# Selective-scan mixer, routed experts, cross attention and FP8 feed-forward layer

A Trainium2 kernel in Tile, and a series of changes to it. Each change is traced through the code, then its result is given.

The scan loop walks 64 entries of `SL` (two token halves, two chunk pairs, 16 states); Activation computes the decay, Pool the input products, Vector and Pool the output products, and PE sums them in PSUM. Side work is written as generators, `fill` and `values`, which the loop advances step by step; both use the pool `ps1`, whose tag `ps` has a single slot. `prep_v` stores products of the context and the value and output weights to `vw_d` in DRAM, and later phases route tokens to experts slot by slot, then run attention and the FP8 feed-forward per token tile. Inside `tc.manual_schedule` the listed engines follow the order of the code. Semaphores between engines, and the release of a slot after its last recorded reader, are generated from the recorded accesses.

## The inputs

The reference program's inputs, by name, type and shape:

~~~text
x: float32 [4, 256, 256]
ctx_1024: float32 [4, 64, 128]
L0_attn_ln_in_w: float32 [256]
L0_attn_in_proj_w: float32 [1024, 256]
L0_attn_conv_w: float32 [512, 4]
L0_attn_conv_b: float32 [512]
L0_attn_x_proj_w: float32 [160, 512]
L0_attn_dt_ln_w: float32 [128]
L0_attn_b_ln_w: float32 [16]
L0_attn_c_ln_w: float32 [16]
L0_attn_dt_proj_w: float32 [512, 128]
L0_attn_dt_proj_b: float32 [512]
L0_attn_A_log: float32 [512, 16]
L0_attn_D_param: float32 [512]
L0_attn_out_proj_w: float32 [256, 512]
L0_attn_ln_ff_w: float32 [256]
L0_attn_router_w: float32 [8, 256]
L0_attn_w1: float32 [8, 704, 256]
L0_attn_w3: float32 [8, 704, 256]
L0_attn_w2: float32 [8, 256, 704]
L0_xattn_Wq: float32 [256, 2048]
L0_xattn_Wk: float32 [128, 2048]
L0_xattn_Wv: float32 [128, 2048]
L0_xattn_Wo: float32 [2048, 256]
L0_xattn_gq: float32 [128]
L0_xattn_gk: float32 [128]
L0_ffn_w_gate: float32 [704, 256]
L0_ffn_w_up: float32 [704, 256]
L0_ffn_w_down: float32 [256, 704]
L0_ffn_up_reorder_index: int32 [256]
L0_ffn_down_reorder_index: int32 [704]
~~~

## The kernel

This version passes the check below. Parts that the changes do not touch are left out, as marked.

~~~python
import itertools
import math
from contextlib import ExitStack
import concourse.bass as bass
import concourse.tile as tile
from concourse import mybir
from concourse.masks import make_identity
from concourse._compat import with_exitstack
F32 = mybir.dt.float32
I32 = mybir.dt.int32
AF = mybir.ActivationFunctionType
ALU = mybir.AluOpType
AX = mybir.AxisListType
PSUM = bass.MemoryType.PSUM
P = 128
B, L, D = 4, 256, 256
T = B * L
NT = T // P
KD = D // P
DI, N, R, KC = 512, 16, 128, 4
NC = DI // P
E, I = 8, 704
H, HD, S, CD = 16, 128, 64, 128
GH = 4
HALF = 512
HI = I // 2
ICH = [(o, min(P, I - o)) for o in range(0, I, P)]
NI = len(ICH)
NSLOT = (2 * T + E * (P - 1)) // P
EPS_M, EPS_A, EPS_LN = 1e-6, 1e-5, 1e-5
FP8_MAX = 448.0
_COLS = [
# ... lines 33 to 35 left out
COL = {}
# ... lines 37 to 40 left out
NCOL = _o
# ... lines 42 to 49 left out
):
    nc = tc.nc
    mult, add, sub = ALU.mult, ALU.add, ALU.subtract
    def rsqrt_mean(o, ss, n, eps):
        nc.vector.tensor_scalar(o, ss, 1.0 / n, eps, mult, add)
        nc.vector.reciprocal(o, o)
        nc.scalar.activation(o, o, AF.Sqrt)
    def layernorm(buf, t, pool):
        st = pool.tile([P, 6], F32, tag="ln_st", name="ln_st", bufs=2)
        mv = pool.tile([P, 2], F32, tag="ln_mv", name="ln_mv", bufs=2)
        rs = pool.tile([P, 1], F32, tag="ln_rs", name="ln_rs", bufs=2)
        nc.vector.bn_stats(st, buf[:, t, :])
        nc.vector.bn_aggr(mv, st)
        rsqrt_mean(rs, mv[:, 1:2], 1, EPS_LN)
        nc.vector.tensor_scalar(buf[:, t, :], buf[:, t, :], mv[:, 0:1], rs, sub, mult)
    def round_fp8(o, q, m):
        nc.vector.tensor_single_scalar(
            m.bitcast(I32), q.bitcast(I32), 0x7F800000, op=ALU.bitwise_and
        )
        nc.vector.tensor_scalar(m, m, 2.0**-6, 1.5 * 2.0**20, ALU.max, mult)
        nc.gpsimd.tensor_tensor(q, q, m, add)
        nc.gpsimd.tensor_tensor(o, q, m, sub)
    def fp8_scale(sc, rsc, amax):
        nc.vector.tensor_scalar_mul(sc, amax, 1.0 / FP8_MAX)
        nc.vector.reciprocal(rsc, sc)
    const = ctx.enter_context(tc.tile_pool(name="const", bufs=1))
    x_sb = const.tile([P, NT, D], F32, name="x_sb")
# ... lines 77 to 82 left out
    pk = const.tile([P, NCOL], F32, name="pk")
    nc.scalar.dma_start(pk, pack)
    def col(name):
        o, w = COL[name]
        return pk[:, o : o + w]
    idx_up = const.tile([P, KD], I32, name="idx_up")
    nc.scalar.dma_start(idx_up, up_idx)
    idx_dn = const.tile([P, NI], I32, name="idx_dn")
    nc.scalar.dma_start(idx_dn, dn_idx)
    rtr = const.tile([P, KD, E], F32, name="rtr")
    nc.scalar.dma_start(rtr, routerT.rearrange("(k p) e -> p k e", p=P))
    ident = const.tile([P, P], F32, name="ident")
    make_identity(nc, ident)
    identb = const.tile([P, P], mybir.dt.bfloat16, name="identb")
    nc.vector.tensor_copy(identb, ident)
    ones = const.tile([P, P], F32, name="ones")
    nc.gpsimd.memset(ones, 1.0)
    onesb = const.tile([P, P], mybir.dt.bfloat16, name="onesb")
    nc.gpsimd.memset(onesb, 1.0)
    low = const.tile([P, E, E], F32, name="low")
# ... lines 103 to 107 left out
    a_neg = const.tile([P, NC * N], F32, name="a_neg")
    gqk = const.tile([P, 1], F32, name="gqk")
    nc.vector.tensor_tensor(gqk, col("gq"), col("gk"), mult)
    mask_up = const.tile([P, D], F32, name="mask_up")
    cnt_up = const.tile([P, KD], F32, name="cnt_up")
    cnt_dn = const.tile([P, NI], F32, name="cnt_dn")
    sel2 = const.tile([P, 2, NT, E], F32, name="sel2")
    g2 = const.tile([P, 2, NT], F32, name="g2")
    place = const.tile([P, 2, 2, NT], F32, name="place")
    thr = const.tile([P, E], F32, name="thr")
# ... lines 118 to 120 left out
    num = const.tile([P, P], F32, name="num")
    nc.gpsimd.iota(num, pattern=[[1, P]], base=0, channel_multiplier=0, allow_small_or_imprecise_dtypes=True)
    me = const.tile([P, 1], F32, name="me")
    nc.gpsimd.iota(me, pattern=[[1, 1]], base=0, channel_multiplier=1, allow_small_or_imprecise_dtypes=True)
    upto = const.tile([P, E, E], F32, name="upto")
# ... lines 126 to 130 left out
    before = const.tile([P, P], mybir.dt.bfloat16, name="before")
# ... lines 132 to 136 left out
    picks = const.tile([P, NT, E], mybir.dt.bfloat16, name="picks")
    pre = const.tile([P, NT + 1, E], mybir.dt.bfloat16, name="pre")
    nc.gpsimd.memset(pre[:, 0, :], 0.0)
    total = const.tile([P, E], F32, name="total")
    es_i = const.tile([P, NSLOT], I32, name="es_i")
    tok_i = const.tile([P, NSLOT], I32, name="tok_i")
    yrow_i = const.tile([P, 2, NT], I32, name="yrow_i")
    BF16 = mybir.dt.bfloat16
    HT = NT // 2
    HB = B // 2
    W = R + 2 * N
    dram = ctx.enter_context(tc.tile_pool(name="dram", bufs=1, space=bass.MemoryType.DRAM))
    b_d = dram.tile([2, 2 * N, HALF], F32, name="b_d")
    vw_d = dram.tile([B, P, H // 2, D], F32, name="vw_d")
    flat_d = dram.tile([T, D], F32, name="flat_d")
    ys_d = dram.tile([NSLOT * P, D], F32, name="ys_d")
    mctx = ctx.enter_context(ExitStack())
    mb = mctx.enter_context(tc.tile_pool(name="mb", bufs=1))
    h0ctx = ctx.enter_context(ExitStack())
    h0p = h0ctx.enter_context(tc.tile_pool(name="h0p", bufs=1, side="right"))
    hp = (h0p, mb)
    zs = [mb.tile([P, NC, HALF], F32, name=f"zs{h}") for h in range(2)]
    xc = [hp[h].tile([P, NC, HALF], F32, name=f"xc{h}") for h in range(2)]
    dt = [hp[h].tile([P, NC, HALF], F32, name=f"dt{h}") for h in range(2)]
    dtx = [hp[h].tile([P, NC, HALF], F32, name=f"dtx{h}") for h in range(2)]
    bc3 = mb.tile([3 * 2 * N, T], BF16, name="bc3")
    sel = mb.tile([3 * 2 * N, N, P], BF16, name="sel")
    opT = mb.tile([P, NC, D], F32, name="opT")
    qctx = ctx.enter_context(ExitStack())
    psy = qctx.enter_context(tc.tile_pool(name="psy", bufs=1, space=PSUM))
    psc = qctx.enter_context(tc.tile_pool(name="psc", bufs=1, space=PSUM))
    ps1 = qctx.enter_context(tc.tile_pool(name="ps1", bufs=1, space=PSUM))
    pctx = ctx.enter_context(ExitStack())
    a1 = pctx.enter_context(tc.tile_pool(name="a1", bufs=1, side="right"))
    ipT = a1.tile([P, KD, 2 * DI], F32, name="ipT")
    for k in range(KD):
        nc.sync.dma_start(ipT[:, k, :], in_projT[k * P : (k + 1) * P, :])
    xpT = a1.tile([P, NC, W], F32, name="xpT")
    dpT = a1.tile([P, DI], F32, name="dpT")
# ... lines 176 to 178 left out
    taps = a1.tile([P, NC * KC, P], F32, name="taps")
    def norm_in(h):
        ts = range(h * HT, (h + 1) * HT)
        hn = a1.tile([P, HT, D], F32, tag=f"hn{h}", name=f"hn{h}")
        ss = a1.tile([P, HT], F32, tag=f"ss{h}", name=f"ss{h}")
        for i, t in enumerate(ts):
            nc.scalar.activation(hn[:, i, :], x_sb[:, t, :], AF.Square, accum_out=ss[:, i : i + 1])
        rsqrt_mean(ss, ss, D, EPS_M)
        for i, t in enumerate(ts):
            nc.vector.tensor_scalar_mul(hn[:, i, :], x_sb[:, t, :], ss[:, i : i + 1])
        return hn
    def in_part(h, hn, bank):
        hsT = a1.tile([P, KD, HALF], F32, tag="hsT", name="hsT")
# ... lines 192 to 199 left out
        xpad = a1.tile([P, NC, HB, L + KC - 1], F32, tag="xpad", name="xpad")
# ... lines 201 to 213 left out
    def conv_part(h, xpad, ps, early):
        cw, cb = col("conv_w"), col("conv_b")
        acc = a1.tile([P, 2, HB, L], F32, tag="conv", name="conv") if early else None
        for c in (2, 3, 0, 1):
# ... lines 218 to 224 left out
            else:
                v = ps.tile([P, HALF], F32, tag="ps", name="p_cv")
# ... lines 227 to 240 left out
    def z_part(h, hsT, ps):
        for c in range(NC):
            pt = ps.tile([P, HALF], F32, tag="ps", name="p_z")
            for k in range(KD):
                nc.tensor.matmul(
                    pt, ipT[:, k, (NC + c) * P : (NC + c + 1) * P], hsT[:, k, :], start=(k == 0), stop=(k == KD - 1)
                )
            yield
            nc.scalar.copy(zs[h][:, c, :], pt)
    def dt_part(h, hsT, ps, early):
        cs = slice(h * HALF, (h + 1) * HALF)
        G = W // N
        sq = a1.tile([P, HT, W], F32, tag="sp_u", name="sq")
        xdb = a1.tile([P, HT, W], F32, tag="hn0", name="xdb")
        s10 = a1.tile([P, HT, G], F32, tag="s10", name="s10")
        s1 = a1.tile([P, HT], F32, tag="s1", name="s1")
        for i2 in range(HT // 2):
            pt = ps.tile([P, HALF], F32, tag="ps", name="p_xp")
# ... lines 259 to 290 left out
        dtT = a1.tile([P, HALF], F32, tag="dtT", name="dtT")
        bt = a1.tile([n2, HALF], F32, tag="bt", name="bt")
        rest = a1.tile([n2, HALF], F32, tag="rest", name="rest")
        part = a1.tile([n2, HALF], BF16, tag="part", name="part")
        pt = ps.tile([P, HALF], F32, tag="ps", name="p_dtT")
# ... lines 296 to 299 left out
        pt = ps.tile([P, HALF], F32, tag="ps", name="p_bcT")
# ... lines 301 to 314 left out
        u = a1.tile([P, NC, HALF], F32, tag="sp_u", name="sp_u")
# ... lines 316 to 318 left out
        if early:
            pts = []
            for c in range(NC):
                pt = ps.tile([P, HALF], F32, tag="ps", name="p_dt")
# ... lines 323 to 341 left out
        for c in range(NC):
            pt = ps.tile([P, HALF], F32, tag="ps", name="p_dt")
# ... lines 344 to 367 left out
    def last_of_dt(h, chunks):
        for c in chunks:
            nc.gpsimd.tensor_tensor(dt[h][:, c, :], dt[h][:, c, :], dtx[h][:, c, :], add)
            nc.gpsimd.tensor_tensor(dtx[h][:, c, :], dt[h][:, c, :], xc[h][:, c, :], mult)
            yield
    def out_part(h, ps, ob, chunks):
        if chunks[0] == 0:
            res[h] = ob.tile([P, HT, D], F32, tag="res", name=f"res{h}")
        for i in range(HT):
            t = h * HT + i
            pt = ps.tile([P, HALF], F32, tag="ps", name="p_op")
            for c in chunks:
                nc.tensor.matmul(
                    pt[:, 0:D], zs[h][:, c, i * P : (i + 1) * P], opT[:, c, :],
                    start=(c == chunks[0]), stop=(c == chunks[-1]),
                )
            yield
            o = res[h][:, i, :]
            nc.vector.tensor_tensor(o, pt[:, 0:D], x_sb[:, t, :] if chunks[0] == 0 else o, add)
    def after_scan(h, ps, ob, late):
        fn = ob.tile([P, HT, D], F32, tag="fn", name="fn")
        ss = ob.tile([P, HT], F32, tag="o_ss", name="o_ss")
# ... lines 390 to 400 left out
        flatT = ob.tile([P, KD, HALF], F32, tag="flatT", name="flatT")
        for k in range(KD):
            pt = ps.tile([P, HALF], F32, tag="ps", name="p_flT")
# ... lines 404 to 411 left out
        pl = ps.tile([P, HALF], F32, tag="ps", name="p_rt")
# ... lines 413 to 420 left out
        pr = ob.tile([P, HT, E], F32, tag="prob", name="prob")
        st = ob.tile([P, HT], F32, tag="rt_st", name="rt_st")
# ... lines 423 to 435 left out
        gt = ob.tile(full, BF16, tag="rt_gt", name="rt_gt")
        eq = ob.tile(full, BF16, tag="rt_eq", name="rt_eq")
# ... lines 438 to 441 left out
        rank = ob.tile([P, HT, E], F32, tag="rank", name="rank")
# ... lines 443 to 447 left out
        pc = ps.tile([P, HALF], F32, tag="ps", name="p_cum")
# ... lines 449 to 458 left out
        both = ob.tile([P, 2, HT, E], F32, tag="both", name="both")
        pf = ob.tile([P, 2, HT], F32, tag="pf", name="pf")
        pi = ob.tile([P, 2, 2, HT], I32, tag="pi", name="pi")
# ... lines 462 to 474 left out
    SL = [(h, c0, n) for h in range(2) for c0 in range(0, NC, 2) for n in range(N)]
    two = [P, 2, HALF]
    ET = mybir.EngineType
    def run(g):
        for _ in g:
            pass
    with tc.tile_pool(name="psp", bufs=4, space=PSUM) as psp:
        warm = a1.tile([P, 1], F32, name="warm")
# ... lines 483 to 486 left out
        hsT, xpad = in_part(0, hn0, lambda n: psp.tile([P, HALF], F32, tag="ps", name=n))
# ... lines 488 to 490 left out
        def bank(n):
            pool, tag = next(ring)
            return pool.tile([P, HALF], F32, tag=tag, name=n)
# ... lines 494 to 500 left out
    sp = mctx.enter_context(tc.tile_pool(name="sp", bufs=2))
    pda_ctx = ctx.enter_context(ExitStack())
    pda = pda_ctx.enter_context(tc.tile_pool(name="pda", bufs=1, space=PSUM))
    das = [pda.tile([P, 2, HB, L], F32, tag=f"da{j}", name=f"da{j}") for j in range(2)]
# ... lines 505 to 507 left out
    M = len(SL) // 2
    def by_pool(i):
        return i % 4 == 1 and i < N if i < M else i % 3 == 1
    def load_b(i):
        h, c0, n = SL[i]
        bBs[i] = sp.tile([P, HALF], F32, tag="bB", name="bB", bufs=3)
        nc.sync.dma_start(bBs[i], b_d[h, n : n + 1, :].to_broadcast([P, HALF]))
        if by_pool(i):
            cBs[i] = sp.tile([P, HALF], F32, tag="cB", name="cB", bufs=2)
            nc.sync.dma_start(cBs[i], b_d[h, N + n : N + n + 1, :].to_broadcast([P, HALF]))
    def decay(i):
        h, c0, n = SL[i]
        for j in range(2):
            c = c0 + j
            nc.scalar.activation(
                das[i % 2][:, j, :, 1:], dt[h][:, c, :].rearrange("p (b l) -> p b l", l=L)[:, :, 1:], AF.Exp,
                scale=a_neg[:, c * N + n : c * N + n + 1],
            )
    def inp(i):
        h, c0, n = SL[i]
        dbxs[i] = sp.tile([P, 2, HALF], F32, tag="dbx", name="dbx", bufs=3)
        nc.gpsimd.tensor_tensor(
            dbxs[i], dtx[h][:, c0 : c0 + 2, :], bBs.pop(i).unsqueeze(1).to_broadcast(two), mult
        )
    def cmat(i):
        while i < len(SL) and by_pool(i):
            i += 1
        if i < len(SL):
            h, c0, n = SL[i]
            pcs[i] = psc.tile([P, HALF], F32, tag="pc", name="pC")
            nc.tensor.matmul(pcs[i], sel[:, n, :], bc3[:, h * HALF : (h + 1) * HALF], start=True, stop=True)
    def finish(i, last):
        h, c0, n = SL[i]
        for j in range(2):
            c = c0 + j
            yd = sp.tile([P, HALF], F32, tag="yd", name="yd", bufs=2)
            nc.vector.scalar_tensor_tensor(yd, xc[h][:, c, :], col("d_par")[:, c : c + 1], ys[i][j], mult, add)
            eng = nc.vector if last else nc.gpsimd
            eng.tensor_tensor(zs[h][:, c, :], zs[h][:, c, :], yd, mult)
    def silu_z(h):
        nc.scalar.activation(zs[h], zs[h], AF.Silu)
    def load_w2(e):
        nf = I // P
        nc.sync.dma_start(w2r[:, 0:nf, e, :], w2T[e, 0 : nf * P, :].rearrange("(k p) d -> p k d", p=P))
        nc.sync.dma_start(w2r[0 : I - nf * P, nf, e, :], w2T[e, nf * P : I, :])
    def late_half():
        tail = last_of_dt(0, range(2, NC))
        for _ in conv_part(1, xpad, ps1, False):
            next(tail, None)
            yield
        yield from dt_part(1, hsT, ps1, False)
    GQ = 4
    def prep_v(vp, ps):
        cT = vp.tile([P, B * S], F32, name="cT_v")
        nc.sync.dma_start(cT, ctxT)
        ws = {}
        def load(q):
            if q < H // GQ:
                wt = vp.tile([P, HALF], F32, tag="wv_t", name="wv_t", bufs=2)
                nc.sync.dma_start(wt, wv[:, q * HALF : (q + 1) * HALF])
                w2 = vp.tile([P, GQ, D], F32, tag="wo_t", name="wo_t", bufs=2)
                nc.sync.dma_start(w2, wo[q * HALF : (q + 1) * HALF, :].rearrange("(h p) d -> p h d", p=P))
                ws[q] = wt, w2
        load(0)
        load(1)
        yield
        for q in range(H // GQ):
            wt, w2 = ws.pop(q)
            vT = vp.tile([P, GQ, B * S], F32, tag="vT", name="vT")
            for j in range(0, GQ, 2):
                pt = ps.tile([P, HALF], F32, tag="ps", name="p_vT")
# ... lines 579 to 583 left out
                yield
                nc.scalar.copy(vT[:, j : j + 2, :].rearrange("p h s -> p (h s)"), pt)
                yield
            for j in range(GQ // 2):
                for b2 in range(B // 2):
                    pt = ps.tile([P, HALF], F32, tag="ps", name="p_vw")
# ... lines 590 to 597 left out
                    yield
                    st = vp.tile([P, 2, D], F32, tag="vw_st", name="vw_st", bufs=2)
                    nc.scalar.copy(st.rearrange("p b d -> p (b d)"), pt)
                    nc.sync.dma_start(
                        vw_d[2 * b2 : 2 * b2 + 2, :, q * (GQ // 2) + j, :].rearrange("b p d -> p b d"), st
                    )
                    yield
            load(q + 2)
    fill = late_half()
    values = iter(())
    with_values = range(M + 16, M + 28)
    res, hcs = {}, {}
    for i in range(3):
        load_b(i)
    def ysum(i):
        h, c0, n = SL[i]
        ys[i] = ys[i - 1] if n else [psy.tile([P, HALF], F32, tag=f"y{j}", name=f"py{j}") for j in range(2)]
        hc = hcs.pop(i)
        for j in range(2):
            nc.tensor.matmul(ys[i][j], ident, hc[:, j, :], start=(n == 0), stop=(n == N - 1))
    with tc.manual_schedule(engines={ET.PE, ET.DVE, ET.Activation, ET.Pool}):
# ... lines 619 to 622 left out
        for i, (h, c0, n) in enumerate(SL):
            hs = sp.tile([P, 2 * HALF], F32, tag="hs", name="hs", bufs=3)
            hcs[i] = sp.tile([P, 2, HALF], F32, tag="hc", name="hc", bufs=3)
# ... lines 626 to 628 left out
            )
            if n == 1 and i > N:
                finish(i - 2, False)
            hv = hs.rearrange("p (c t) -> p c t", c=2)
            if not by_pool(i):
                nc.vector.tensor_tensor(hcs[i], hv, pcs.pop(i).unsqueeze(1).to_broadcast(two), mult)
            if i == M - 2:
                run(fill)
                fill = last_of_dt(1, range(2, NC))
            if i == M + 2:
                pctx.close()
                h0ctx.close()
                moew = ctx.enter_context(ExitStack())
                mw = moew.enter_context(tc.tile_pool(name="mw", bufs=1, side="right"))
                w2r = mw.tile([P, NI, E, D], F32, name="w2r")
                octx = ctx.enter_context(ExitStack())
                ob = octx.enter_context(tc.tile_pool(name="ob", bufs=1, side="right"))
                vctx = ctx.enter_context(ExitStack())
                vp = vctx.enter_context(tc.tile_pool(name="vp", bufs=1, side="right"))
                values = prep_v(vp, ps1)
                next(values)
            if i + 3 < len(SL):
                load_b(i + 3)
            if i in with_values:
                if i > with_values[0]:
                    next(values)
                next(values)
            elif i == with_values[-1] + 1:
                next(values)
            if i + 1 < len(SL):
                decay(i + 1)
            if i in with_values:
                next(values)
            if i + 2 < len(SL):
                inp(i + 2)
            if by_pool(i):
                nc.gpsimd.tensor_tensor(hcs[i], hv, cBs.pop(i).unsqueeze(1).to_broadcast(two), mult)
            else:
                cmat(i + 1)
            if i > 0:
                ysum(i - 1)
            if i == M + 2:
                fill = itertools.chain(fill, out_part(0, ps1, ob, range(NC)), after_scan(0, ps1, ob, False))
            if i == with_values[-1] + 1:
                assert next(values, None) is None
                assert next(fill, 0) == 0
                fill = itertools.chain(fill, out_part(1, ps1, ob, range(2)))
            if i in with_values:
                next(values)
            else:
                next(fill, None)
                if i in (M + 10, M + 15):
                    next(fill, None)
            if i > M + 2 and i % 3 == 0 and (i - M - 3) // 3 < E:
                load_w2((i - M - 3) // 3)
            if i == 3:
                silu_z(0)
            if i == M + 3:
                silu_z(1)
        run(fill)
        vctx.close()
        ysum(len(SL) - 1)
# ... lines 691 to 693 left out
    m_d = dram.tile([B, P, KD, H, S], F32, name="m_d")
    wgu_d = dram.tile([2, P, KD, 2, I], BF16, name="wgu_d")
    wdn_d = dram.tile([2, P, NI, D], BF16, name="wdn_d")
    sgu_d = dram.tile([2, I], F32, name="sgu_d")
    sdn_d = dram.tile([D], F32, name="sdn_d")
    def prep_k(kv, ps):
        cT = kv.tile([P, B * S], F32, name="cT")
        nc.scalar.dma_start(cT, ctxT)
        wts = {}
        def load_k(q):
            if q < H // GQ:
                wts[q] = kv.tile([P, HALF], F32, tag="wkv", name="wk_t", bufs=1)
                nc.scalar.dma_start(wts[q], wk[:, q * HALF : (q + 1) * HALF])
        def load_q(q):
            t = kv.tile([P, KD, HALF], F32, tag="wq_t", name="wq_t", bufs=1)
            nc.scalar.dma_start(t, wq[:, q * HALF : (q + 1) * HALF].rearrange("(k p) c -> p k c", p=P))
            return t
# ... lines 711 to 713 left out
        def begin(q, wqt):
            wt = wts.pop(q)
            ks = kss[q] = kv.tile([P, 2, GQ, HD], F32, tag="ks", name="ks", bufs=2)
            ss = kv.tile([P, 2, GQ], F32, tag="k_ss", name="k_ss", bufs=2)
            for m in range(2):
                pt = ps.tile([P, HALF], F32, tag="ps", name="p_k")
                nc.tensor.matmul(pt, cT[:, m * P : (m + 1) * P], wt, start=True, stop=True)
                yield
                sq = kv.tile([P, HALF], F32, tag="k_sq", name="k_sq", bufs=1)
# ... lines 723 to 726 left out
            wqT = wqTs[q] = kv.tile([P, KD, GQ, P], F32, tag="wqT", name="wqT", bufs=2)
            for k in range(KD):
                pt = ps.tile([P, HALF], F32, tag="ps", name="p_wqT")
# ... lines 730 to 737 left out
        def end(q):
            kT = kv.tile([P, GQ, B * S], F32, tag="kT", name="kT", bufs=1)
            ks, wqT = kss.pop(q), wqTs.pop(q)
            for m in range(2):
                pt = ps.tile([P, HALF], F32, tag="ps", name="p_kT")
# ... lines 743 to 748 left out
            for k in range(KD):
                mst = kv.tile([P, B, GQ, S], F32, tag="mst", name="mst", bufs=2)
                for j in range(0, GQ, 2):
                    pt = ps.tile([P, HALF], F32, tag="ps", name="p_m")
# ... lines 753 to 772 left out
    def slot_table(ps, pool):
        nsl = pool.tile([P, E], F32, name="nsl")
        end = pool.tile([P, E], F32, name="end")
        first = pool.tile([P, E], F32, name="first")
        ee = pool.tile([P, E, E], F32, name="ee")
        J = 2 * NT
        rows = ob.tile([P, J, P], BF16, tag="flatT", name="rows")
        both = pool.tile([P, 2, NT, E], F32, name="py_both")
        slot = pool.tile([P, 2, NT], F32, name="slot")
        at = pool.tile([P, J, NSLOT], BF16, name="at")
        tk = pool.tile([P, 2, J, NSLOT], BF16, name="tk")
# ... lines 784 to 811 left out
        pt = ps.tile([P, HALF], F32, tag="ps", name="p_tok")
# ... lines 813 to 817 left out
        es = pool.tile([P, NSLOT], F32, name="es")
        done = pool.tile([P, NSLOT, E], F32, name="done")
# ... lines 820 to 826 left out
        tf = pool.tile([P, NSLOT], F32, name="tok_f")
# ... lines 828 to 832 left out
    def slot_load(s):
        if s < NSLOT:
            xs[s] = xsp.tile([P, D], F32, tag="xs", name="xs")
            nc.gpsimd.indirect_dma_start(
                out=xs[s], out_offset=None, in_=flat_d,
                in_offset=bass.IndirectOffsetOnAxis(ap=tok_i[:, s : s + 1], axis=0),
            )
    ectx = ctx.enter_context(ExitStack())
    with ExitStack() as gctx, tc.manual_schedule(engines={ET.PE, ET.DVE, ET.Activation, ET.Pool}):
        pso = gctx.enter_context(tc.tile_pool(name="pso", bufs=8, space=PSUM))
        run(out_part(1, pso, ob, range(2, NC)))
        mctx.close()
        kvp = gctx.enter_context(tc.tile_pool(name="kv", bufs=1, side="right"))
        kv = prep_k(kvp, pso)
        next(kv)
        wup = ectx.enter_context(tc.tile_pool(name="wup", bufs=1))
        w13 = [wup.tile([P, E, 2 * I], F32, name=f"w13_{k}") for k in range(KD)]
# ... lines 850 to 854 left out
        xsp = ectx.enter_context(tc.tile_pool(name="xsp", bufs=3))
# ... lines 856 to 862 left out
    def counts(ps, pool, mask_dn):
        iota = pool.tile([P, I], F32, tag="wd", name="iota")
# ... lines 865 to 867 left out
        for idx, n, cnt, mask in ((idx_up, D, cnt_up, mask_up), (idx_dn, I, cnt_dn, mask_dn)):
            chunks = [(o, min(P, n - o)) for o in range(0, n, P)]
            idf = pool.tile([P, NI], F32, tag="idf", name="idf", bufs=2)
            nc.vector.tensor_copy(idf[:, 0 : len(chunks)], idx)
            row = pool.tile([P, I], F32, tag="wd_m", name="cntrow")
            parts = [(0, n)] if n <= HALF else [(0, n // 2), (n // 2, n - n // 2)]
            for o2, w2 in parts:
                ohs = []
                for i, (o, w) in enumerate(chunks):
                    oh = pool.tile([P, HI], BF16, tag="oh", name="onehot", bufs=NI)
# ... lines 878 to 882 left out
                pt = ps.tile([P, HALF], F32, tag="ps", name="p_cnt")
# ... lines 884 to 890 left out
            pc = ps.tile([P, HALF], F32, tag="ps", name="p_cntc")
# ... lines 892 to 895 left out
    def prep_ffn(fw, ps):
        mask_dn = fw.tile([P, I], F32, name="mask_dn")
        yield from counts(ps, fw, mask_dn)
        mcol = fw.tile([P, NI], F32, name="mcol")
# ... lines 900 to 903 left out
        def gather(i):
            o, w = ICH[i]
            wt = fw.tile([P, 2, D], F32, tag="wgu", name="wgu", bufs=2)
            nc.gpsimd.indirect_dma_start(
                out=wt[:w].rearrange("p g d -> p (g d)"), out_offset=None, in_=w_gu,
                in_offset=bass.IndirectOffsetOnAxis(ap=idx_dn[:w, i : i + 1], axis=0),
            )
            return wt
        def round_gu(i, wt):
            o, w = ICH[i]
            m = fw.tile([P, 2, D], F32, tag="w_m", name="w_m", bufs=1)
            wb = fw.tile([P, 2, D], BF16, tag="w_b", name="w_b", bufs=2)
            sc = fw.tile([P, 2, 3], F32, tag="w_sc", name="w_sc", bufs=2)
# ... lines 917 to 926 left out
        def turn_gu(i, wb):
            o, w = ICH[i]
            pt = ps.tile([P, 2 * HALF], BF16, tag="ps", name="p_wT")
# ... lines 930 to 933 left out
            st = fw.tile([P, 2, KD, 2, P], BF16, tag="w_st", name="w_st", bufs=2)
# ... lines 935 to 942 left out
        def round_dn(r, wt):
            m = fw.tile([P, I], F32, tag="wd_m", name="wd_m", bufs=1)
            wb = fw.tile([P, I], BF16, tag="wd_b", name="wd_b", bufs=2)
            sc = fw.tile([P, 3], F32, tag="wd_sc", name="wd_sc", bufs=2)
            nc.vector.tensor_tensor(wt, wt, mask_dn, mult)
            nc.vector.tensor_reduce(sc[:, 0:1], wt, AX.X, ALU.max, apply_absolute_value=True)
            fp8_scale(sc[:, 1:2], sc[:, 2:3], sc[:, 0:1])
            nc.vector.tensor_scalar_mul(wt, wt, sc[:, 2:3])
            round_fp8(wb, wt, m)
            nc.sync.dma_start(sdn_d[r * P : (r + 1) * P].unsqueeze(1), sc[:, 1:2])
            return wb
        def turn_dn(r, wb):
            pt = ps.tile([P, 2 * HALF], BF16, tag="ps", name="p_wdT")
            for i, (o, w) in enumerate(ICH):
                nc.tensor.transpose(pt[:w, i * P : (i + 1) * P], wb[:, o : o + w], identb)
            st = fw.tile([P, 2, NI, P], BF16, tag="wd_st", name="wd_st", bufs=1)
# ... lines 959 to 966 left out
        def load_dn(r):
            wt = fw.tile([P, I], F32, tag="wd", name="wd", bufs=1)
            nc.sync.dma_start(wt, w_down[r * P : (r + 1) * P, :])
            return wt
# ... lines 971 to 991 left out
    UCH = [(o, min(HALF, 2 * I - o)) for o in range(0, 2 * I, HALF)]
    with ExitStack() as sctx, tc.manual_schedule(engines={ET.PE, ET.DVE, ET.Activation, ET.Pool}):
        sl = sctx.enter_context(tc.tile_pool(name="sl", bufs=2, side="right"))
        fwctx = sctx.enter_context(ExitStack())
        fw = fwctx.enter_context(tc.tile_pool(name="fw", bufs=1, side="right"))
        pgu = sctx.enter_context(tc.tile_pool(name="pgu", bufs=2, space=PSUM))
        ps = sctx.enter_context(tc.tile_pool(name="psM", bufs=2, space=PSUM))
        xT, gus, hs, ex = {}, {}, {}, {}
        def slot_rows(s):
            if s >= NSLOT:
                return
            ex[s] = nc.tensor.snap(nc.tensor.value_load(es_i[0:1, s : s + 1], min_val=0, max_val=E - 1))
            r = xs.pop(s)
            pt = ps.tile([P, HALF], F32, tag="ps", name="p_xT")
            for k in range(KD):
                nc.tensor.transpose(pt[:, k * P : (k + 1) * P], r[:, k * P : (k + 1) * P], ident)
            xT[s] = sl.tile([P, KD, P], F32, tag="xT", name="xT")
            nc.scalar.activation(xT[s][:, 0, :], pt[:, 0:P], AF.Copy, scale=col("ln_ff")[:, 0:1])
            nc.vector.tensor_scalar_mul(xT[s][:, 1, :], pt[:, P : 2 * P], col("ln_ff")[:, 1:2])
        def slot_up(s):
            pt = gus[s] = pgu.tile([P, len(UCH), HALF], F32, tag="gu", name="p_gu13")
            x = xT.pop(s)
            for c, (o, w) in enumerate(UCH):
                if c == len(UCH) - 1:
                    yield
                for k in range(KD):
                    nc.tensor.matmul(
                        pt[:, c, 0:w], x[:, k, :],
                        w13[k][:, bass.DynSlice(ex[s], 1), o : o + w].rearrange("p e i -> p (e i)"),
                        start=(k == 0), stop=(k == KD - 1),
                    )
        def slot_act(s):
            v = gus.pop(s).rearrange("p c i -> p (c i)")
            g = sl.tile([P, I], F32, tag="sg", name="sg")
            nc.scalar.activation(g, v[:, 0:I], AF.Silu)
            hs[s] = sl.tile([P, I], F32, tag="h", name="h")
            nc.vector.tensor_tensor(hs[s], g, v[:, I : 2 * I], mult)
        def slot_down(s):
            h = hs.pop(s)
            hT = sl.tile([P, NI, P], F32, tag="hT", name="hT")
            pa = ps.tile([P, HALF], F32, tag="ps", name="p_hTa")
# ... lines 1033 to 1035 left out
            pb = ps.tile([P, HALF], F32, tag="ps", name="p_hTb")
# ... lines 1037 to 1051 left out
            y = sl.tile([P, D], F32, tag="y", name="y")
            nc.vector.tensor_copy(y, po)
            eng = nc.sync if s < NSLOT - 2 else nc.scalar
            eng.dma_start(ys_d[s * P : (s + 1) * P, :], y)
        fill = prep_ffn(fw, ps)
        next(fill)
        slot_rows(0)
        for s in range(NSLOT + 1):
            if s < NSLOT:
                slot_load(s + 3)
                slot_rows(s + 1)
                up = slot_up(s)
                next(up)
            down = slot_down(s - 1) if s else iter(())
            next(down, None)
            if s < NSLOT:
                run(up)
            next(down, None)
            if s < NSLOT:
                slot_act(s)
            if s == NSLOT - 1:
                run(fill)
                fwctx.close()
                ectx.close()
                late = ctx.enter_context(tc.tile_pool(name="late", bufs=1))
                wq_sb = late.tile([P, KD, H * HD], F32, name="wq_sb")
                nc.sync.dma_start(wq_sb, wq.rearrange("(k p) c -> p k c", p=P))
                kvl = ctx.enter_context(tc.tile_pool(name="kvl", bufs=2))
                mb_of, vw_of = {}, {}
                def load_mb(b, eng=nc.sync):
                    mb_of[b] = kvl.tile([P, KD, H * S], F32, tag="mb", name="mb")
                    eng.dma_start(mb_of[b], m_d[b].rearrange("p k h s -> p k (h s)"))
                def load_vw(b, eng=nc.sync):
                    vw_of[b] = kvl.tile([P, H // 2, D], F32, tag="vw", name="vw")
                    eng.dma_start(vw_of[b], vw_d[b])
                load_mb(0)
            run(down)
            next(fill, None)
    moew.close()
    lt2 = ctx.enter_context(tc.tile_pool(name="lt2", bufs=1, side="right"))
    wgu = [lt2.tile([P, KD, 2, I], BF16, name=f"wgu{j}") for j in range(2)]
    wdn = [lt2.tile([P, NI, D], BF16, name=f"wdn{j}") for j in range(2)]
    sgu_row = lt2.tile([P, 2, I], F32, name="sgu_row")
    sdn_row = lt2.tile([P, D], F32, name="sdn_row")
    with ExitStack() as xctx:
        wk2 = xctx.enter_context(tc.tile_pool(name="wk2", bufs=2, side="right"))
        ps = xctx.enter_context(tc.tile_pool(name="psX", bufs=4, space=PSUM))
        pw = xctx.enter_context(tc.tile_pool(name="psW", bufs=2, space=PSUM))
        ygs = {}
        with tc.manual_schedule(engines={ET.Pool}):
            for t in range(NT):
                for j in range(2):
                    y = ygs[t, j] = wk2.tile([P, D], F32, tag="yg", name="yg", bufs=2 * NT)
                    nc.gpsimd.indirect_dma_start(
                        out=y, out_offset=None, in_=ys_d,
                        in_offset=bass.IndirectOffsetOnAxis(ap=yrow_i[:, j, t : t + 1], axis=0),
                    )
                if t == 1:
                    load_vw(0, nc.gpsimd)
                if t == 3:
                    nc.gpsimd.dma_start(sgu_row, sgu_d.unsqueeze(0).to_broadcast([P, 2, I]))
                    nc.gpsimd.dma_start(sdn_row, sdn_d.unsqueeze(0).to_broadcast([P, D]))
                    for j in range(2):
                        nc.gpsimd.dma_start(wgu[j], wgu_d[j])
                if t == 5:
                    for j in range(2):
                        nc.gpsimd.dma_start(wdn[j], wdn_d[j])
                    load_mb(1, nc.gpsimd)
                    load_vw(1, nc.gpsimd)
        def combine(t):
            if t < NT:
                for j in range(2):
                    nc.vector.scalar_tensor_tensor(
                        x_sb[:, t, :], ygs.pop((t, j)), g2[:, j, t : t + 1], x_sb[:, t, :], mult, add
                    )
                layernorm(x_sb, t, wk2)
        combine(0)
        combine(1)
        def stage_scores(t):
            mb = mb_of[t * P // L]
            x1T = wk2.tile([P, KD, P], F32, tag="x1T", name="x1T")
            pt = ps.tile([P, HALF], F32, tag="ps", name="p_x1T")
            for k in range(KD):
                nc.tensor.transpose(pt[:, k * P : (k + 1) * P], x_sb[:, t, k * P : (k + 1) * P], ident)
            nc.scalar.copy(x1T.rearrange("p k t -> p (k t)"), pt[:, 0 : KD * P])
            ssq = wk2.tile([P, H], F32, tag="ssq", name="ssq")
            for q in range(H // GQ):
                pq = ps.tile([P, HALF], F32, tag="ps", name="p_q")
                for k in range(KD):
                    nc.tensor.matmul(
                        pq, x1T[:, k, :], wq_sb[:, k, q * HALF : (q + 1) * HALF],
                        start=(k == 0), stop=(k == KD - 1),
                    )
                q2 = wk2.tile([P, HALF], F32, tag="q2", name="q2")
                nc.scalar.activation(q2, pq, AF.Square)
                nc.vector.tensor_reduce(
                    ssq[:, q * GQ : (q + 1) * GQ], q2.rearrange("p (h d) -> p h d", d=HD), AX.X, add
                )
            rq = wk2.tile([P, H], F32, tag="rq", name="rq")
            rsqrt_mean(rq, ssq, HD, EPS_A)
            nc.vector.tensor_scalar_mul(rq, rq, 1.0 / math.sqrt(HD))
            psc = pw.tile([P, 2, HALF], F32, tag="pw", name="p_sc")
            for c in range(2):
                for k in range(KD):
                    nc.tensor.matmul(
                        psc[:, c, :], x1T[:, k, :], mb[:, k, c * HALF : (c + 1) * HALF],
                        start=(k == 0), stop=(k == KD - 1),
                    )
            v = wk2.tile([P, H, S], F32, tag="v", name="v")
            full = [P, H, S]
            st = wk2.tile([P, 2, H], F32, tag="st", name="st")
            nc.vector.tensor_tensor(
                v, psc.rearrange("p c (h s) -> p (c h) s", s=S), rq.unsqueeze(2).to_broadcast(full), mult
            )
            nc.vector.tensor_reduce(st[:, 0], v, AX.X, ALU.max)
            nc.gpsimd.tensor_tensor(v, v, st[:, 0].unsqueeze(2).to_broadcast(full), sub)
            nc.scalar.activation(v, v, AF.Exp)
            nc.vector.tensor_reduce(st[:, 1], v, AX.X, add)
            nc.vector.reciprocal(st[:, 1], st[:, 1])
            nc.gpsimd.tensor_tensor(v, v, st[:, 1].unsqueeze(2).to_broadcast(full), mult)
            return v
        def stage_attend(t, v):
            vw = vw_of[t * P // L]
            aT = wk2.tile([P, H // 2, P], F32, tag="aT", name="aT")
            for c in range(2):
                pt = ps.tile([P, HALF], F32, tag="ps", name="p_aT")
# ... lines 1178 to 1183 left out
            po = ps.tile([P, HALF], F32, tag="ps", name="p_av")
# ... lines 1185 to 1190 left out
        def quantize(q, src, sc, w, tag):
            m = wk2.tile([P, w], F32, tag=f"{tag}_m", name=f"{tag}_m")
            f = wk2.tile([P, w], F32, tag=f"{tag}_f", name=f"{tag}_f")
            nc.vector.tensor_reduce(sc[:, 2:3], src, AX.X, ALU.max, apply_absolute_value=True)
            fp8_scale(sc[:, 0:1], sc[:, 1:2], sc[:, 2:3])
            nc.vector.tensor_scalar_mul(f, src, sc[:, 1:2])
            round_fp8(q, f, m)
        def stage_up(t):
            xm = wk2.tile([P, D], F32, tag="xm", name="xm")
            xq = wk2.tile([P, D], BF16, tag="xq", name="xq")
            sx = wk2.tile([P, 3], F32, tag="sx", name="sx")
            nc.gpsimd.tensor_tensor(xm, x_sb[:, t, :], mask_up, mult)
            quantize(xq, xm, sx, D, "x")
            pt = ps.tile([P, 2 * HALF], BF16, tag="ps", name="p_xqT")
            for k in range(KD):
                nc.tensor.transpose(pt[:, k * P : (k + 1) * P], xq[:, k * P : (k + 1) * P], identb)
            xqT = wk2.tile([P, KD, P], BF16, tag="xqT", name="xqT")
            nc.scalar.copy(xqT.rearrange("p k t -> p (k t)"), pt[:, 0 : KD * P])
            tb = wk2.tile([P, I], F32, tag="tb", name="tb")
            for h in range(2):
                hs = slice(h * HI, (h + 1) * HI)
                pg = pw.tile([P, 2, HALF], F32, tag="pw", name="p_gu")
                for g in range(2):
                    for k in range(KD):
                        for j in range(2):
                            nc.tensor.matmul(
                                pg[:, g, 0:HI], xqT[:, k, :], wgu[j][:, k, g, hs],
                                start=(k == 0 and j == 0), stop=(k == KD - 1 and j == 1),
                            )
                gu = wk2.tile([P, 2, HI], F32, tag="gu", name="gu")
                nc.vector.tensor_tensor(gu, pg[:, :, 0:HI], sgu_row[:, :, hs], mult)
                s = wk2.tile([P, HI], F32, tag="f_s", name="f_s")
                nc.scalar.activation(s, gu[:, 0, :], AF.Silu, scale=sx[:, 0:1])
                nc.vector.scalar_tensor_tensor(tb[:, hs], gu[:, 1, :], sx[:, 0:1], s, mult, mult)
            return tb
        def stage_down(t, tb):
            tq = wk2.tile([P, I], BF16, tag="tq", name="tq")
            sx = wk2.tile([P, 3], F32, tag="st_t", name="st_t")
            quantize(tq, tb, sx, I, "t")
            pt = ps.tile([P, 2 * HALF], BF16, tag="ps", name="p_tT")
            for i, (o, w) in enumerate(ICH):
                nc.tensor.transpose(pt[:w, i * P : (i + 1) * P], tq[:, o : o + w], identb)
            tT = wk2.tile([P, NI, P], BF16, tag="tT", name="tT")
# ... lines 1234 to 1236 left out
            po = ps.tile([P, HALF], F32, tag="ps", name="p_fo")
            for i, (o, w) in enumerate(ICH):
                for j in range(2):
                    nc.tensor.matmul(
                        po[:, 0:D], tT[:w, i, :], wdn[j][:w, i, :],
                        start=(i == 0 and j == 0), stop=(i == NI - 1 and j == 1),
                    )
            y = wk2.tile([P, D], F32, tag="y", name="y")
            nc.vector.tensor_tensor(y, po[:, 0:D], sdn_row, mult)
            nc.vector.scalar_tensor_tensor(x_sb[:, t, :], y, sx[:, 0:1], x_sb[:, t, :], mult, add)
            layernorm(x_sb, t, wk2)
            nc.sync.dma_start(out[t * P : (t + 1) * P, :], x_sb[:, t, :])
        vs, tbs = {}, {}
        for i in range(NT + 3):
            if i < NT:
                if i % 2 == 0 and 2 <= i // 2 + 1 < B:
                    load_mb(i // 2 + 1)
                    load_vw(i // 2 + 1)
                combine(i + 2)
                vs[i] = stage_scores(i)
            if 0 <= i - 1 < NT:
                stage_attend(i - 1, vs.pop(i - 1))
            if 0 <= i - 2 < NT:
                tbs[i - 2] = stage_up(i - 2)
            if 0 <= i - 3 < NT:
                stage_down(i - 3, tbs.pop(i - 3))
def _layout(inp):
# ... lines 1264 to 1268 left out
    def cols(v):
        v = v.reshape(v.shape[0] // P, P, -1)
        return v.transpose(1, 0, 2).reshape(P, -1)
# ... lines 1272 to 1280 left out
    def index(v):
        if v.dtype.itemsize == 8:
            v = np.ascontiguousarray(v).view(np.int32).reshape(-1, 2)[:, 0]
        n = -(-v.size // P) * P
        o = np.zeros(n, np.int32)
        o[: v.size] = v
        return o.reshape(-1, P).T
# ... lines 1288 to 1306 left out
def kernel(**inputs):
# ... lines 1308 to 1311 left out
    for name, a in _layout(inputs).items():
        arrays[f"in_{name}_dram"] = a
        args.append(
            nc.dram_tensor(f"in_{name}_dram", a.shape, mybir.dt.from_np(a.dtype), kind="ExternalInput").ap()
        )
    args.append(nc.dram_tensor("out_0_dram", (T, D), F32, kind="ExternalOutput").ap())
# ... lines 1318 to 1322 left out
~~~

## The check

Each version is built for the chip and then run in the instruction-level simulator with its race detector on. The run must end, and the outputs must be finite and agree with the reference within bounds. A version can fail by a data race (a PSUM bank conflict among them), a semaphore race, a deadlock, NaN or inf, wrong values, a read of memory that it has not written, or a refusal by the build. The simulator fills memory that was never written with NaN and refuses most reads of bytes that still belong to an earlier tile. Tile gives a tile its slot at its first write; tiles of one tag take their slots in the order in which the code first writes them, while other ready work may be reordered; a deadlock over slots is found when the kernel is built.

## Change 1, to the kernel above

~~~diff
--- before.py
+++ after.py
@@ -581,7 +581,6 @@
                         pt[:, o * B * S : (o + 1) * B * S], wt[:, (j + o) * HD : (j + o + 1) * HD], cT,
                         start=True, stop=True,
                     )
-                yield
                 nc.scalar.copy(vT[:, j : j + 2, :].rearrange("p h s -> p (h s)"), pt)
                 yield
             for j in range(GQ // 2):
@@ -595,7 +594,6 @@
                                 vT[:, 2 * j + o, bb * S : (bb + 1) * S], w2[:, 2 * j + o, :],
                                 start=True, stop=True,
                             )
-                    yield
                     st = vp.tile([P, 2, D], F32, tag="vw_st", name="vw_st", bufs=2)
                     nc.scalar.copy(st.rearrange("p b d -> p (b d)"), pt)
                     nc.sync.dma_start(
@@ -649,16 +647,8 @@
                 next(values)
             if i + 3 < len(SL):
                 load_b(i + 3)
-            if i in with_values:
-                if i > with_values[0]:
-                    next(values)
-                next(values)
-            elif i == with_values[-1] + 1:
-                next(values)
             if i + 1 < len(SL):
                 decay(i + 1)
-            if i in with_values:
-                next(values)
             if i + 2 < len(SL):
                 inp(i + 2)
             if by_pool(i):
@@ -1078,13 +1068,13 @@
                 nc.sync.dma_start(wq_sb, wq.rearrange("(k p) c -> p k c", p=P))
                 kvl = ctx.enter_context(tc.tile_pool(name="kvl", bufs=2))
                 mb_of, vw_of = {}, {}
-                def load_mb(b, eng=nc.sync):
+                def load_batch(b):
                     mb_of[b] = kvl.tile([P, KD, H * S], F32, tag="mb", name="mb")
-                    eng.dma_start(mb_of[b], m_d[b].rearrange("p k h s -> p k (h s)"))
-                def load_vw(b, eng=nc.sync):
+                    nc.sync.dma_start(mb_of[b], m_d[b].rearrange("p k h s -> p k (h s)"))
                     vw_of[b] = kvl.tile([P, H // 2, D], F32, tag="vw", name="vw")
-                    eng.dma_start(vw_of[b], vw_d[b])
-                load_mb(0)
+                    nc.sync.dma_start(vw_of[b], vw_d[b])
+                load_batch(0)
+                load_batch(1)
             run(down)
             next(fill, None)
     moew.close()
@@ -1098,26 +1088,14 @@
         ps = xctx.enter_context(tc.tile_pool(name="psX", bufs=4, space=PSUM))
         pw = xctx.enter_context(tc.tile_pool(name="psW", bufs=2, space=PSUM))
         ygs = {}
-        with tc.manual_schedule(engines={ET.Pool}):
-            for t in range(NT):
+        def gather_y(t):
+            if t < NT:
                 for j in range(2):
-                    y = ygs[t, j] = wk2.tile([P, D], F32, tag="yg", name="yg", bufs=2 * NT)
+                    y = ygs[t, j] = wk2.tile([P, D], F32, tag="yg", name="yg", bufs=8)
                     nc.gpsimd.indirect_dma_start(
                         out=y, out_offset=None, in_=ys_d,
                         in_offset=bass.IndirectOffsetOnAxis(ap=yrow_i[:, j, t : t + 1], axis=0),
                     )
-                if t == 1:
-                    load_vw(0, nc.gpsimd)
-                if t == 3:
-                    nc.gpsimd.dma_start(sgu_row, sgu_d.unsqueeze(0).to_broadcast([P, 2, I]))
-                    nc.gpsimd.dma_start(sdn_row, sdn_d.unsqueeze(0).to_broadcast([P, D]))
-                    for j in range(2):
-                        nc.gpsimd.dma_start(wgu[j], wgu_d[j])
-                if t == 5:
-                    for j in range(2):
-                        nc.gpsimd.dma_start(wdn[j], wdn_d[j])
-                    load_mb(1, nc.gpsimd)
-                    load_vw(1, nc.gpsimd)
         def combine(t):
             if t < NT:
                 for j in range(2):
@@ -1125,6 +1103,13 @@
                         x_sb[:, t, :], ygs.pop((t, j)), g2[:, j, t : t + 1], x_sb[:, t, :], mult, add
                     )
                 layernorm(x_sb, t, wk2)
+        for t in range(4):
+            gather_y(t)
+        for j in range(2):
+            nc.sync.dma_start(wgu[j], wgu_d[j])
+            nc.sync.dma_start(wdn[j], wdn_d[j])
+        nc.sync.dma_start(sgu_row, sgu_d.unsqueeze(0).to_broadcast([P, 2, I]))
+        nc.sync.dma_start(sdn_row, sdn_d.unsqueeze(0).to_broadcast([P, D]))
         combine(0)
         combine(1)
         def stage_scores(t):
@@ -1250,8 +1235,8 @@
         for i in range(NT + 3):
             if i < NT:
                 if i % 2 == 0 and 2 <= i // 2 + 1 < B:
-                    load_mb(i // 2 + 1)
-                    load_vw(i // 2 + 1)
+                    load_batch(i // 2 + 1)
+                gather_y(i + 4)
                 combine(i + 2)
                 vs[i] = stage_scores(i)
             if 0 <= i - 1 < NT:
~~~

The change drops two yields from `prep_v` and most `next(values)` calls in the scan loop, and turns the Pool-scheduled tail loads into `gather_y`, `load_batch` and plain loads on `nc.sync`. Two things are to be checked: whether the remaining `next(values)` calls carry `prep_v` to its end, so that all of `vw_d` is written before `load_batch` reads it, and whether each `yg` slot is read by `combine` before `gather_y` refills it.

Without the two yields, one `q` of `prep_v` has two steps for `p_vT` and four for `p_vw`. With the initial `yield` after `load(1)` that makes 1 + 4 × 6 = 25 steps up to the last store. The calls left are one at `i == M + 2`, twelve in `with_values = range(M + 16, M + 28)`, and the one inside `assert next(values, None) is None`: 14. The assertion cannot object, because a bare `yield` also gives None. Step 14 ends after the first `vT` copy of `q` = 2, and `vctx.close()` then gives up the pool `vp`.

The stores index `vw_d` by `q * (GQ // 2) + j`, so only 0 to 3 of `H // 2` = 8 are written. `load_batch(0)` reads all eight of `vw_d[0]`, and half of those hold NaN.

`yg` has 8 slots, two per `t`. `gather_y(i + 4)` refills those of `t` = `i`, and `combine(i)` stands before the loop or in iteration `i - 2`, so that place holds.

Verdict: it produces NaN or inf.

Result: the version produced NaN or inf.

~~~text
NonfiniteError: vw_d_116 has 131072 nan elements, 50%
~~~

## Change 2, to the kernel above

~~~diff
--- before.py
+++ after.py
@@ -581,7 +581,6 @@
                         pt[:, o * B * S : (o + 1) * B * S], wt[:, (j + o) * HD : (j + o + 1) * HD], cT,
                         start=True, stop=True,
                     )
-                yield
                 nc.scalar.copy(vT[:, j : j + 2, :].rearrange("p h s -> p (h s)"), pt)
                 yield
             for j in range(GQ // 2):
@@ -595,7 +594,6 @@
                                 vT[:, 2 * j + o, bb * S : (bb + 1) * S], w2[:, 2 * j + o, :],
                                 start=True, stop=True,
                             )
-                    yield
                     st = vp.tile([P, 2, D], F32, tag="vw_st", name="vw_st", bufs=2)
                     nc.scalar.copy(st.rearrange("p b d -> p (b d)"), pt)
                     nc.sync.dma_start(
@@ -649,16 +647,8 @@
                 next(values)
             if i + 3 < len(SL):
                 load_b(i + 3)
-            if i in with_values:
-                if i > with_values[0]:
-                    next(values)
-                next(values)
-            elif i == with_values[-1] + 1:
-                next(values)
             if i + 1 < len(SL):
                 decay(i + 1)
-            if i in with_values:
-                next(values)
             if i + 2 < len(SL):
                 inp(i + 2)
             if by_pool(i):
@@ -669,16 +659,11 @@
                 ysum(i - 1)
             if i == M + 2:
                 fill = itertools.chain(fill, out_part(0, ps1, ob, range(NC)), after_scan(0, ps1, ob, False))
-            if i == with_values[-1] + 1:
-                assert next(values, None) is None
-                assert next(fill, 0) == 0
+            if i == M + N + 2:
                 fill = itertools.chain(fill, out_part(1, ps1, ob, range(2)))
-            if i in with_values:
-                next(values)
-            else:
-                next(fill, None)
-                if i in (M + 10, M + 15):
-                    next(fill, None)
+            if next(fill, "end") == "end" and i > M + 2:
+                next(values, None)
+                next(values, None)
             if i > M + 2 and i % 3 == 0 and (i - M - 3) // 3 < E:
                 load_w2((i - M - 3) // 3)
             if i == 3:
@@ -686,6 +671,7 @@
             if i == M + 3:
                 silu_z(1)
         run(fill)
+        run(values)
         vctx.close()
         ysum(len(SL) - 1)
         finish(len(SL) - 1, True)
@@ -1078,13 +1064,13 @@
                 nc.sync.dma_start(wq_sb, wq.rearrange("(k p) c -> p k c", p=P))
                 kvl = ctx.enter_context(tc.tile_pool(name="kvl", bufs=2))
                 mb_of, vw_of = {}, {}
-                def load_mb(b, eng=nc.sync):
+                def load_batch(b):
                     mb_of[b] = kvl.tile([P, KD, H * S], F32, tag="mb", name="mb")
-                    eng.dma_start(mb_of[b], m_d[b].rearrange("p k h s -> p k (h s)"))
-                def load_vw(b, eng=nc.sync):
+                    nc.sync.dma_start(mb_of[b], m_d[b].rearrange("p k h s -> p k (h s)"))
                     vw_of[b] = kvl.tile([P, H // 2, D], F32, tag="vw", name="vw")
-                    eng.dma_start(vw_of[b], vw_d[b])
-                load_mb(0)
+                    nc.sync.dma_start(vw_of[b], vw_d[b])
+                load_batch(0)
+                load_batch(1)
             run(down)
             next(fill, None)
     moew.close()
@@ -1098,26 +1084,14 @@
         ps = xctx.enter_context(tc.tile_pool(name="psX", bufs=4, space=PSUM))
         pw = xctx.enter_context(tc.tile_pool(name="psW", bufs=2, space=PSUM))
         ygs = {}
-        with tc.manual_schedule(engines={ET.Pool}):
-            for t in range(NT):
+        def gather_y(t):
+            if t < NT:
                 for j in range(2):
-                    y = ygs[t, j] = wk2.tile([P, D], F32, tag="yg", name="yg", bufs=2 * NT)
+                    y = ygs[t, j] = wk2.tile([P, D], F32, tag="yg", name="yg", bufs=8)
                     nc.gpsimd.indirect_dma_start(
                         out=y, out_offset=None, in_=ys_d,
                         in_offset=bass.IndirectOffsetOnAxis(ap=yrow_i[:, j, t : t + 1], axis=0),
                     )
-                if t == 1:
-                    load_vw(0, nc.gpsimd)
-                if t == 3:
-                    nc.gpsimd.dma_start(sgu_row, sgu_d.unsqueeze(0).to_broadcast([P, 2, I]))
-                    nc.gpsimd.dma_start(sdn_row, sdn_d.unsqueeze(0).to_broadcast([P, D]))
-                    for j in range(2):
-                        nc.gpsimd.dma_start(wgu[j], wgu_d[j])
-                if t == 5:
-                    for j in range(2):
-                        nc.gpsimd.dma_start(wdn[j], wdn_d[j])
-                    load_mb(1, nc.gpsimd)
-                    load_vw(1, nc.gpsimd)
         def combine(t):
             if t < NT:
                 for j in range(2):
@@ -1125,6 +1099,13 @@
                         x_sb[:, t, :], ygs.pop((t, j)), g2[:, j, t : t + 1], x_sb[:, t, :], mult, add
                     )
                 layernorm(x_sb, t, wk2)
+        for t in range(4):
+            gather_y(t)
+        for j in range(2):
+            nc.sync.dma_start(wgu[j], wgu_d[j])
+            nc.sync.dma_start(wdn[j], wdn_d[j])
+        nc.sync.dma_start(sgu_row, sgu_d.unsqueeze(0).to_broadcast([P, 2, I]))
+        nc.sync.dma_start(sdn_row, sdn_d.unsqueeze(0).to_broadcast([P, D]))
         combine(0)
         combine(1)
         def stage_scores(t):
@@ -1250,8 +1231,8 @@
         for i in range(NT + 3):
             if i < NT:
                 if i % 2 == 0 and 2 <= i // 2 + 1 < B:
-                    load_mb(i // 2 + 1)
-                    load_vw(i // 2 + 1)
+                    load_batch(i // 2 + 1)
+                gather_y(i + 4)
                 combine(i + 2)
                 vs[i] = stage_scores(i)
             if 0 <= i - 1 < NT:
~~~

The change advances `values` only when `fill` is exhausted, finishes it with `run(values)`, drops two yields from `prep_v`, and reissues the tail loads through `gather_y`, `load_batch` and plain loads on `nc.sync`. Two things are to be checked: whether `fill` and `prep_v` never hold unread tiles of the one `ps` slot in `ps1` across each other's steps, and whether `out_part(1, ...)`, chained at `M + N + 2`, reads `zs[1]` only after `finish`.

A bare `yield` gives None, so `next(fill, "end") == "end"` is true only once the chain has returned, and a returned generator has issued the reads of every `ps` tile it wrote. Only then do the two `next(values, None)` calls run. In the other direction, both yields left in the `q` loop of `prep_v` stand behind an `nc.scalar.copy` from `pt`, so `prep_v` holds nothing unread when `fill` is extended or finished by `run(fill)`. The single slot is free at each handover, and `run(values)` completes all four `q` before `vctx.close()`.

`M + N + 2` is 50. Entries 32 to 47 of `SL` are `h` = 1, `c0` = 0. `ysum(47)` is issued at `i` = 48, and at `i` = 49 the line `finish(i - 2, False)` writes chunks 0 and 1 of `zs[1]`. `out_part(1, ps1, ob, range(2))` starts no earlier than 50 and reads just those two, so its matmuls wait on writes already recorded.

In the tail, `gather_y(i + 4)` refills the `yg` slots of tile `i`, whose `combine(i)` precedes it.

Verdict: it passes the check.

Result: the version passed the check.

## Change 3, on top of change 2

This one passes the check and is taken as given; later changes start from it.

~~~diff
--- before.py
+++ after.py
@@ -603,7 +603,6 @@
             load(q + 2)
     fill = late_half()
     values = iter(())
-    with_values = range(M + 16, M + 28)
     res, hcs = {}, {}
     for i in range(3):
         load_b(i)
~~~

## Change 4, on top of change 3

~~~diff
--- before.py
+++ after.py
@@ -594,6 +594,7 @@
                                 vT[:, 2 * j + o, bb * S : (bb + 1) * S], w2[:, 2 * j + o, :],
                                 start=True, stop=True,
                             )
+                    yield
                     st = vp.tile([P, 2, D], F32, tag="vw_st", name="vw_st", bufs=2)
                     nc.scalar.copy(st.rearrange("p b d -> p (b d)"), pt)
                     nc.sync.dma_start(
~~~

The change puts a yield between the matmuls into `p_vw` and the `nc.scalar.copy` that reads that tile. Two things are to be checked: whether the paired `next(values, None)` calls never leave `p_vw` unread in the one `ps` slot of `ps1` when `fill` next takes it, and whether `run(values)` still issues every remaining store to `vw_d` before `vctx.close()`.

The call at `i == M + 2` takes the initial `yield` alone; in the loop `values` then moves by two back-to-back calls. One `q` now has two `p_vT` steps, each ending behind its copy into `vT`, and four `p_vw` tiles of two steps each: matmuls, then copy and store. That is 10 steps, or five pairs. The first pair covers both `p_vT` tiles, and each of the other four starts and ends one `p_vw`. Since 10 is even, the next `q` again begins a pair, and the new pause always falls between the two calls, where `fill` is not stepped. When `fill` is extended at `i == M + N + 2`, the slot holds nothing unread.

After the loop `run(fill)` exhausts `fill`, and `run(values)` resumes `prep_v` until it returns. Its stores run over four `q`, two `j` and two `b2`, 16 in all, so `q * (GQ // 2) + j` takes 0 to 7 and the batches 0 to 3: the whole of `vw_d`. `vctx.close()` stands behind both lines, and each `vw_st` copy is followed by its own store.

Verdict: it passes the check.

Result: the version passed the check.

## Change 5, on top of change 3

~~~diff
--- before.py
+++ after.py
@@ -581,6 +581,7 @@
                         pt[:, o * B * S : (o + 1) * B * S], wt[:, (j + o) * HD : (j + o + 1) * HD], cT,
                         start=True, stop=True,
                     )
+                yield
                 nc.scalar.copy(vT[:, j : j + 2, :].rearrange("p h s -> p (h s)"), pt)
                 yield
             for j in range(GQ // 2):
~~~

The change puts a yield between the matmuls into `p_vT` and the `nc.scalar.copy` into `vT`. Two things are to be checked: whether every pause with `p_vT` unread ends before `fill` writes another tile in the one `ps` slot of `ps1`, and whether the steps in the loop together with `run(values)` still finish all stores to `vw_d` before `vctx.close()`.

Each `p_vT` tile now takes two steps, matmuls and then the copy into `vT`, while each `p_vw` tile takes one, ending behind its copy and its store. With two `p_vT` and four `p_vw` tiles, one `q` has 4 + 4 = 8 steps. The initial `yield` is used up by the single call at `i == M + 2`, and the loop afterwards calls `next(values, None)` twice in a row. The pairs of a `q` are therefore one `p_vT`, the other `p_vT`, two `p_vw`, two `p_vw`, and the next `q` starts a fresh pair. The pause with `p_vT` unread falls between the two calls, where no statement steps `fill`. In a pair of `p_vw`, the second tile's matmuls follow the first tile's copy in the code, so the one slot passes on.

Whatever the loop leaves, `run(values)` exhausts, after `run(fill)` has emptied `fill` and before `vctx.close()`. The 16 stores cover `q * (GQ // 2) + j` from 0 to 7 for all four batches. `load(q + 2)` follows the last matmul that reads `w2` of that `q`, so two `wo_t` slots suffice.

Verdict: it passes the check.

Result: the version passed the check.
